# A change to a kernel

A Trainium2 kernel in raw Bass. Each change is traced through the code before it is run; then its result is given, and at the end why.

## The inputs

From the reference program:

~~~python
kernel_name = 'mk_macaron_d2_jaxref_r8_d034b1'
~~~

The reference program's inputs, by name, type and shape:

~~~text
L0_attn_x: float32 [8, 256, 128]
L0_attn_Wqkv: float32 [384, 128]
L0_attn_Wproj: float32 [128, 128]
L0_attn_bproj: float32 [128]
L0_ffn_norm_g: float32 [128]
L0_ffn_norm_b: float32 [128]
L0_ffn_slot_g: float32 [128]
L0_ffn_slot_b: float32 [128]
L0_ffn_scale: float32 [1]
L0_ffn_slot_embeds: float32 [16, 64, 128]
L0_ffn_Wg: float32 [16, 128, 256]
L0_ffn_bg: float32 [16, 256]
L0_ffn_Wu: float32 [16, 128, 256]
L0_ffn_bu: float32 [16, 256]
L0_ffn_Wd: float32 [16, 256, 128]
L0_ffn_bd: float32 [16, 128]
L1_attn_Wq: float32 [128, 128]
L1_attn_Wk: float32 [128, 128]
L1_attn_Wv: float32 [128, 128]
L1_attn_Wo: float32 [128, 128]
L1_attn_bo: float32 [128]
L1_attn_proj: float32 [16, 32, 8]
L1_ffn_w1_w: float32 [512, 128]
L1_ffn_w1_s: float32 [512]
L1_ffn_w2_w: float32 [512, 128]
L1_ffn_w2_s: float32 [512]
L1_ffn_h1_w: float32 [512, 512]
L1_ffn_h1_s: float32 [512]
L1_ffn_h2_w: float32 [512, 512]
L1_ffn_h2_s: float32 [512]
L1_ffn_w3_w: float32 [128, 512]
L1_ffn_w3_s: float32 [128]
~~~

## The kernel

This version passes the check below. Parts that the changes do not touch are left out, as marked.

~~~python
from contextlib import ExitStack
import concourse.bass as bass
import concourse.mybir as mybir
import numpy as np
ALU = mybir.AluOpType
ACT = mybir.ActivationFunctionType
F32 = mybir.dt.float32
F32R = mybir.dt.float32r
AX_X = mybir.AxisListType.X
P = 128
BATCHES, SEQ, D = 8, 256, 128
TILES = BATCHES * SEQ // P
# ... lines 13 to 17 left out
HEADS, HD = 16, 8
FEAT = 32
HF = HEADS * FEAT
FG = HF // P
# ... lines 22 to 28 left out
ATT_EPS = 1e-6
QK_SCALE = HD ** -0.5
# ... lines 31 to 45 left out
def as32(ap):
    return ap.bitcast(F32)
def build(nc, ins, out, stages=("m0", "la", "m1", "f0", "fa", "f1")):
    ffns = [st for st in stages if st in ("f0", "f1")]
    before = dict(zip(stages, ("init",) + tuple(stages[:-1])))
    with ExitStack() as ctx:
        def sb(name, shape, dtype=F32, scope=ctx):
            return scope.enter_context(nc.sbuf_tensor(name, shape, dtype))
        sems = {}
        def sem(name):
            stage, _, what = name.partition("_")
            if stage in TOTALS and what != "x":
                name = f"{stage[0]}_{what}"
            if name not in sems:
                sems[name] = ctx.enter_context(nc.semaphore(name))
            return sems[name]
# ... lines 62 to 65 left out
        def plain(eng, value):
            if isinstance(value, int):
# ... lines 68 to 71 left out
        def reached(name, value, eng=None):
            value = value + earlier(name)
            return sem(name), value if eng is None else plain(eng, value)
        def due(value):
            return not isinstance(value, int) or value > 0
        class Steps:
            def __init__(self, name, base=0):
                self.sem, self.n = sem(name), base + earlier(name)
            def step(self):
                self.n = self.n + 1
                return 1
        x = sb("x", [P, TILES, D])
        moments = sb("moments", [P, TILES, 2])
        ident = sb("ident", [P, P])
# ... lines 86 to 91 stand in the diff
        rstd = sb("rstd", [P, 2, 8])
        z_in = sb("z_in", [P, 2, PER, D])
        bproj_bc = sb("bproj_bc", [P, D])
# ... lines 95 to 100 left out
        proj_bd = sb("proj_bd", [P, HF])
# ... lines 102 to 135 left out
        se_r = sb("se_r", [P, 2, ST], F32, moe2)
        moe3 = ExitStack()
        comb = sb("comb", [P, BATCHES, ST, SEQ], F32, moe3)
# ... lines 139 to 145 stand in the diff
        la_o = sb("la_o", [P, 2, 2, SEQ], F32, la)
        la.close()
        moe2.close()
# ... lines 149 to 166 left out
        whole = sb("whole", [P, HK, CHUNK], F32, ffn)
        silu_out = sb("silu_out", [P, 2, CHUNK], F32, ffn)
        y_t = sb("y_t", [P, 2, CHUNK], F32, ffn)
# ... lines 170 to 176 stand in the diff
        fa_phit = sb("fa_phit", [P, 2, PER, FG, P], F32, fa)
        fa_vaug = sb("fa_vaug", [P, 2, PER, FG, VA], F32, fa)
        fa_kv = sb("fa_kv", [P, 2, FG, VA], F32, fa)
        fa_den = sb("fa_den", [P, 2, PER * HEADS], F32, fa)
        fa_o = sb("fa_o", [P, 2, PER, D], F32, fa)
        fa_ot = sb("fa_ot", [P, 2, SEQ], F32, fa)
        fa_y = sb("fa_y", [P, 2, PER, D], F32, fa)
        fa.close()
        l1.close()
        ps = ctx.enter_context(nc.psum_tensor("ps", [P, 8, 512], F32))
        block = ctx.enter_context(nc.Block())
        def batch(b):
            return bass.ds(b * PER, PER) if not isinstance(b, int) else slice(b * PER, b * PER + PER)
        def looped(eng, step, first, last):
            pairs = (last - first) // 2
            with eng.Fori(0, pairs) as it:
                step(it * 2 + first, it + (first // 2), 1)
                step(it * 2 + (first + 1), it + (first + 1) // 2, 0)
        def all_batches(eng, step):
            step(0, 0, 0)
            looped(eng, step, 1, BATCHES - 1)
            step(BATCHES - 1, (BATCHES - 1) // 2, 1)
        def store_slots(copy, j, p, k):
# ... lines 200 to 255 left out
        def _(pool):
# ... lines 257 to 259 left out
            def slot_scale():
                pool.wait_ge(sem("se_moments"), ST)
                go = Steps("se_scale")
                pool.tensor_scalar(se_r[:, 0, :], se_stat[:, :, 7], LN_EPS, None, ALU.add).then_inc(go.sem, go.step())
                pool.wait_ge(go.sem, go.n)
                pool.tensor_tensor(se_r[:, 1, :], se_r[:, 0, :], half_power[:, 0:ST], ALU.pow).then_inc(go.sem, go.step())
            def norm(st, b, p):
                moe_ln = st[0] == "m"
                key = "m" if moe_ln else "a"
                pool.wait_ge(*reached(f"{before[st]}_x", b + 1, pool))
                go = Steps(f"{st}_pool", b * LN_STEPS[key])
                var = moments[:, batch(b), 1]
                r = rstd[:, p, :]
                pool.tensor_tensor(r[:, 0:2], var, eps2[:], ALU.add).then_inc(go.sem, go.step())
                pool.wait_ge(go.sem, plain(pool, go.n))
                pool.tensor_tensor(r[:, 2:4], r[:, 0:2], half_power[:, 0:2], ALU.pow).then_inc(go.sem, go.step())
                pool.wait_ge(go.sem, plain(pool, go.n))
                scale = r[:, 2:4]
                if moe_ln:
                    pool.tensor_tensor(r[:, 4:6], scale, scale, ALU.mult).then_inc(go.sem, go.step())
                    pool.wait_ge(go.sem, plain(pool, go.n))
                    pool.tensor_tensor(r[:, 0:2], r[:, 4:6], var, ALU.mult).then_inc(go.sem, go.step())
                    pool.wait_ge(go.sem, plain(pool, go.n))
                    pool.tensor_scalar(r[:, 4:6], r[:, 0:2], LN_EPS, None, ALU.add).then_inc(go.sem, go.step())
                    pool.wait_ge(go.sem, plain(pool, go.n))
                    pool.tensor_tensor(r[:, 0:2], r[:, 4:6], half_power[:, 0:2], ALU.pow).then_inc(go.sem, go.step())
                    pool.wait_ge(go.sem, plain(pool, go.n))
                    pool.tensor_tensor(r[:, 6:8], r[:, 0:2], scale, ALU.mult).then_inc(go.sem, go.step())
                    pool.wait_ge(go.sem, plain(pool, go.n))
                    scale = r[:, 6:8]
                if due(b - 1):
                    pool.wait_ge(*reached(f"{st}_turned", b - 1, pool))
                if isinstance(b, int) and b == 0 and before[st] != "init":
                    pool.wait_ge(*reached(f"{before[st]}_turned", BATCHES, pool))
                pool.tensor_tensor(z_in[:, p], x[:, batch(b), :],
                                          moments[:, batch(b), 0:1].broadcast_to([P, PER, D]), ALU.subtract).then_inc(go.sem, go.step())
                pool.wait_ge(go.sem, plain(pool, go.n))
                pool.tensor_tensor(z_in[:, p], z_in[:, p], scale.unsqueeze(2).broadcast_to([P, PER, D]), ALU.mult).then_inc(go.sem, go.step())
                if moe_ln:
                    pool.wait_ge(go.sem, plain(pool, go.n))
                    pool.tensor_tensor(z_in[:, p], z_in[:, p],
                                              affine[:, 0:1, :].broadcast_to([P, PER, D]), ALU.mult).then_inc(go.sem, go.step())
                    pool.wait_ge(go.sem, plain(pool, go.n))
                    pool.tensor_tensor(z_in[:, p], z_in[:, p],
                                              affine[:, 1:2, :].broadcast_to([P, PER, D]), ALU.add).then_inc(go.sem, go.step())
            def moe_pool(st):
# ... lines 306 to 310 left out
                def slot_shifts(b, p):
# ... lines 312 to 315 left out
                    pool.tensor_tensor(shift_s[:, p], negmax_s[:, p, :], lnz_s[:, p, :], ALU.subtract).then_inc(go.sem, go.step())
# ... lines 317 to 319 left out
                    pool.tensor_tensor(shift_lo[:, p], shift_s[:, p], as32(shift_hi[:, p]), ALU.subtract).then_inc(go.sem, go.step())
# ... lines 321 to 327 left out
                def step(b, j, p, ahead=True):
                    if ahead:
                        norm(st, b + 2, p)
                    if ahead or isinstance(b, int) and b < BATCHES - 1:
                        slot_shifts(b + 1, 1 - p)
                    if ahead:
                        keep(b + 2, p)
                step(0, 0, 0)
                looped(pool, step, 1, BATCHES - 3)
                step(BATCHES - 3, 2, 1)
                step(BATCHES - 2, 3, 0, False)
                def low_weights(e, p):
                    pool.wait_ge(*reached(f"{st}_whi", e + 1, pool))
                    pool.tensor_tensor(wx_lo[:, p, :], wx[:, p, 0:2 * FE], as32(wx_hi[:, p, :]), ALU.subtract).then_inc(sem(f"{st}_wlo"), 1)
                def low_slots(e, t, p):
                    src = expert_io[:, t + 1, p * CHUNK:p * CHUNK + CHUNK] if isinstance(t, int) else \
                        expert_io[:, bass.ds(t + 1, 1), p * CHUNK:p * CHUNK + CHUNK].rearrange("p a n -> p (a n)")
                    pool.wait_ge(*reached(f"{st}_eshi", e + 1, pool))
                    pool.tensor_tensor(es_lo[:, p, :], src, as32(es_hi[:, p, :]), ALU.subtract).then_inc(sem(f"{st}_eslo"), 1)
                low_weights(0, 0)
                low_weights(1, 1)
                low_slots(0, 0, 0)
                low_slots(1, 0, 1)
                with pool.Fori(1, ST) as t:
# ... lines 352 to 357 stand in the diff
                    moe_pool(st)
                elif st in ("f0", "f1"):
                    for b in range(BATCHES):
                        if b == 4 and st == ffns[0]:
                            if before[st] != "init":
                                pool.wait_ge(sem(f"{before[st]}_x"), BATCHES)
                            pool.wait_ge(sem("ld_ffw"), 16)
                            for n, part in enumerate((slice(H1, H2), slice(H2, ffw.shape[1]))):
                                pool.tensor_scalar(ffw_hi[:, part], ffw[:, part], 1.0, None, ALU.mult).then_inc(sem("deep_w"), 1)
# ... lines 367 to 372 stand in the diff
        def _(pe):
            def turn(dst, src):
                return pe.transpose(dst, src, ident[:])
            def three(dst, a_hi, a_lo, b_hi, b_lo, start, stop):
                pe.matmul(dst, a_hi, b_lo, start=start, stop=False, skip_group_check=True)
                pe.matmul(dst, a_lo, b_hi, start=False, stop=False, skip_group_check=True)
                return pe.matmul(dst, a_hi, b_hi, start=False, stop=stop, skip_group_check=True)
# ... lines 380 to 385 left out
            def moe_tensor(st):
                def tokens(b, p):
                    if due(b * 2):
                        pe.wait_ge(*reached(f"{st}_copied", b * 2))
                    turn_batch(st, b, p, 4)
                def rows(b, p, i):
                    pe.wait_ge(*reached(f"{st}_zthi", b + 1))
                    pe.wait_ge(*reached(f"{st}_ztlo", b + 1))
                    if i == 0 and due(b - 1):
                        pe.wait_ge(*reached(f"{st}_slots_a", b - 1))
                        pe.wait_ge(*reached(f"{st}_slots_b", b - 1))
                    elif i == 1 and due(b * 2):
                        pe.wait_ge(*reached(f"{st}_sub", b * 2))
                    for h in range(2):
                        cut = slice(h * 512, h * 512 + 512)
# ... lines 401 to 403 left out
                def columns(b, p, ks):
                    for k in ks:
                        if due((b - 1) * 4 + (k + 1)):
                            pe.wait_ge(*reached(f"{st}_comb", (b - 1) * 4 + (k + 1)))
                        for h in range(2):
                            t = 2 * k + h
                            cut = slice(t * P, t * P + P)
# ... lines 411 to 413 left out
                def spread(b, p):
                    pe.wait_ge(*reached(f"{st}_shift", b * 3 + 3))
                    pe.wait_ge(*reached(f"{st}_ztlo", min(b + 2, BATCHES) if isinstance(b, int) else b + 2))
# ... lines 417 to 456 left out
                def step(b, j, p, ahead=True, last=False):
                    if not last:
                        rows(b + 1, 1 - p, 0)
                        columns(b + 1, 1 - p, range(4))
                        rows(b + 1, 1 - p, 1)
                    slots(b, p)
                    if ahead:
                        tokens(b + 2, p)
                    if not last:
                        shift(b + 1, 1 - p)
                        spread(b + 1, 1 - p)
# ... lines 468 to 507 left out
                def combine(b, j, p):
                    pe.wait_ge(*reached(f"{st}_staged_a", b + 1))
                    pe.wait_ge(*reached(f"{st}_staged_b", b + 1))
                    if due(b - 1):
                        pe.wait_ge(*reached(f"{st}_x", b - 1))
                    for i in range(PER):
                        for t in range(ST):
                            w = logits[:, p].rearrange("p i (t n) -> p (i t) n", t=ST // PER)
                            mm = pe.matmul(ps[:, 2 * p + i, 0:OW - 1], w[:, t, i * P:i * P + P],
                                           expert_io[:, t, b * OW:b * OW + OW - 1] if isinstance(b, int) else
# ... lines 518 to 523 left out
                all_batches(pe, combine)
            def linear_attention_tensor(st):
                def tokens(b, p):
                    turn_batch(st, b, p, 4 * p + 2)
                def first(b, p):
# ... lines 529 to 535 stand in the diff
                                       start=True, stop=True)
                    mm.then_inc(sem(f"{st}_qkp"), 1)
                    if due(b - 1):
                        pe.wait_ge(*reached(f"{st}_kv", b * 2 - 2))
                    for i in range(PER):
                        mm = pe.matmul(ps[:, B + 1, i * P:i * P + P], la_zt[:, p, i * P:i * P + P], wqkv[:, 2 * D:3 * D],
                                       start=True, stop=True)
                    mm.then_inc(sem(f"{st}_vp"), 1)
                def sums(b, p):
                    B = 4 * p
                    pe.wait_ge(*reached(f"{st}_v", b + 1))
                    pe.wait_ge(*reached(f"{st}_qk", b + 1))
                    for i in range(PER):
                        mm = pe.matmul(ps[:, B + 1, SEQ:SEQ + D + 1], la_qk[:, p, SEQ + i * P:SEQ + i * P + P],
                                       la_v[:, p, i, :], start=i == 0, stop=i == PER - 1)
# ... lines 551 to 564 stand in the diff
                    mm.then_inc(sem(f"{st}_yp"), 1)
                def step(b, j, p):
                    more = not (isinstance(b, int) and b == BATCHES - 1)
# ... lines 568 to 578 stand in the diff
                project(BATCHES - 1, 1)
            def ffn_tensor(st):
                def tokens(c, q):
                    if due(c - 1):
                        pe.wait_ge(*reached(f"{st}_gelu", c // 2 * 4 * HK - HK))
                    turn_batch(st, 2 * c, 0, 6 + q)
                    turn_batch(st, 2 * c + 1, 1, 6 + q, SEQ)
                def gated(c, q, os):
# ... lines 587 to 589 left out
                    for o in os:
                        r = o % 2
                        for which in range(2):
# ... lines 593 to 595 left out
                            elif n >= 2:
                                pe.wait_ge(*reached(f"{st}_silu" if which == 0 else f"{st}_mixed", n - 1))
                            w = slice(which * HID + o * P, which * HID + o * P + P)
                            three(ps[:, 2 * r + which, :], ffw_hi[:, w], ffw_lo[:, w], fz_hi[:, q, :], fz_lo[:, q, :], True, True)\
# ... lines 600 to 644 left out
                first = st == ffns[0]
                if not first:
                    low_parts = pe.value_load(split_w[:], min_val=0, max_val=1)
                for j in range(CHUNKS // 2 + 1):
# ... lines 649 to 660 left out
                    if c < CHUNKS:
                        gated(c + 1, 1, range(HK))
                        if j == 0 and first:
# ... lines 664 to 676 left out
            def favor_tensor(st):
                def tokens(b, p):
                    turn_batch(st, b, p, 1)
# ... lines 680 to 683 left out
                    mm.then_inc(sem(f"{st}_qktp"), 1)
                def values(b, p):
                    for i in range(PER):
# ... lines 687 to 697 stand in the diff
                    if due(b * 5):
                        pe.wait_ge(*reached(f"{st}_maxs", b * 5))
                    for a in range(4):
# ... lines 701 to 703 left out
                def sums(b, p):
# ... lines 705 to 711 left out
                    if due(b):
# ... lines 713 to 734 left out
                def step(b, j, p, ahead=True, last=False):
                    if not last:
                        products(b + 1, 1 - p)
                    sums(b, p)
                    if ahead:
                        tokens(b + 2, p)
                        queries(b + 2, p)
                    outputs(b, p)
                    if ahead:
                        values(b + 2, p)
                    project(b, p)
# ... lines 746 to 754 stand in the diff
                step(BATCHES - 3, 2, 1)
                step(BATCHES - 2, 3, 0, False)
                step(BATCHES - 1, 3, 1, False, True)
            pe.wait_ge(sem("ld_const"), 16)
            for st in stages:
                if before[st] != "init":
                    pe.wait_ge(sem(f"{before[st]}_x"), BATCHES)
                if st == "la" or before[st] == "init" and st != "m0":
                    pe.wait_ge(sem("ld_w"), 16 * 12)
                {"m": moe_tensor, "l": linear_attention_tensor, "f": ffn_tensor}[st[0]](st) if st != "fa" else favor_tensor(st)
        @block.scalar
        def _(act):
            def moe_scalar(st):
                def tokens(b, p):
                    act.wait_ge(*reached(f"{st}_turned", b + 1))
                    act.copy(zt_hi[:, p, :], ps[:, 4, 0:SEQ]).then_inc(sem(f"{st}_zthi"), 1)
                def copies(b, p, i):
                    if i == 0 and due(b - 1):
                        act.wait_ge(*reached(f"{st}_slots", b - 1))
                    act.wait_ge(*reached(f"{st}_rows", b * 2 + (i + 1)))
                    act.copy(logits[:, p, i, :], ps[:, 6 - 2 * i:8 - 2 * i, :].rearrange("p h n -> p (h n)"))\
                        .then_inc(sem(f"{st}_copied"), 1)
                def sums(b, p, ks):
                    for k in ks:
                        act.wait_ge(*reached(f"{st}_maxs", b * 4 + (k + 1)))
                        if due(b * 4 + (k - 1)):
                            act.wait_ge(*reached(f"{st}_zs", b * 4 + (k - 1)))
                        for h in range(2):
                            t = 2 * k + h
                            last = act.activation(junk[:, 2 * (k % 2) + h, :], ps[:, k, h * SEQ:h * SEQ + SEQ], ACT.Exp,
                                                  bias=negmax_s[:, p, t:t + 1], accum_out=zsum_s[:, p, t:t + 1])
# ... lines 786 to 789 left out
                def dispatch(b, p):
                    for i in range(PER):
                        act.wait_ge(*reached(f"{st}_sub", b * 2 + (i + 1)))
                        act.activation(logits[:, p, i, :], logits[:, p, i, :], ACT.Exp).then_inc(sem(f"{st}_disp"), 1)
                def weights(b, p):
                    for k in range(4):
                        act.wait_ge(*reached(f"{st}_shifted", b * 4 + (k + 1)))
                        dst = comb[:, b, 2 * k:2 * k + 2, :] if isinstance(b, int) else comb[:, bass.ds(b, 1), 2 * k:2 * k + 2, :].rearrange("p a t n -> p (a t) n")
                        act.activation(dst, ps[:, k, :].rearrange("p (t n) -> p t n", t=2), ACT.Exp).then_inc(sem(f"{st}_comb"), 1)
                def slots_out(b, j, p):
                    act.wait_ge(*reached(f"{st}_slots", b + 1))
                    store_slots(act.copy, j, p, 0).then_inc(sem(f"{st}_slots_a"), 1)
                def weights_of(e, t, p):
# ... lines 803 to 805 left out
                    act.copy(wx_hi[:, p, :], wx[:, p, 0:2 * FE]).then_inc(sem(f"{st}_whi"), 1)
                def slots_of(e, t, p):
                    src = expert_io[:, t + 1, p * CHUNK:p * CHUNK + CHUNK] if isinstance(t, int) else \
                        expert_io[:, bass.ds(t + 1, 1), p * CHUNK:p * CHUNK + CHUNK].rearrange("p a n -> p (a n)")
                    act.copy(es_hi[:, p, :], src).then_inc(sem(f"{st}_eshi"), 1)
                act.preload_act_table_set("natural_log_exp_and_others")
                tokens(0, 0)
# ... lines 813 to 819 left out
                tokens(1, 1)
                weights(0, 0)
                def step(b, j, p, ahead=True, last=False):
                    if not last:
                        copies(b + 1, 1 - p, 0)
                    dispatch(b, p)
                    if last:
                        act.preload_act_table(ACT.Gelu)
                    if not last:
                        sums(b + 1, 1 - p, (0, 1))
# ... lines 830 to 838 stand in the diff
                looped(act, step, 1, BATCHES - 3)
                step(BATCHES - 3, 2, 1)
                step(BATCHES - 2, 3, 0, False)
# ... lines 842 to 844 left out
                def gelus(e, p):
                    for f in range(2):
                        act.wait_ge(*reached(f"{st}_gate", e * 2 + (f + 1)))
                        if due((e - 1) * 2 + (f + 1)):
                            act.wait_ge(*reached(f"{st}_h", (e - 1) * 2 + (f + 1)))
                        bias = bgu[:, 0, e, f:f + 1] if isinstance(e, int) else bgu[:, 0, bass.ds(e, 1), f]
                        act.activation(gate[:, f, :], ps[:, f, :], ACT.Gelu, bias=bias).then_inc(sem(f"{st}_gelu"), 1)
                def expert(e, t, p, ahead=True):
                    gelus(e, p)
                    if ahead:
# ... lines 855 to 868 left out
                def stage(b, j, p):
                    if due((b - 1) * 2):
                        act.wait_ge(*reached(f"{st}_combined", (b - 1) * 2))
                    src = comb[:, b, 0:ST // 2, :] if isinstance(b, int) else comb[:, bass.ds(b, 1), 0:ST // 2, :].rearrange("p a t n -> p (a t) n")
                    act.copy(logits[:, p, 0, :].rearrange("p (t n) -> p t n", t=ST // 2), src).then_inc(sem(f"{st}_staged_a"), 1)
                all_batches(act, stage)
            def linear_attention_scalar(st):
                def first(b, p):
# ... lines 877 to 888 stand in the diff
                    act.copy(fz_hi[:, q, :], ps[:, 6 + q, :]).then_inc(sem(f"{st}_zthi"), 1)
                def silus(c, q, os):
                    for o in os:
# ... lines 892 to 899 left out
                def high(n):
                    c, o = n // HK, n % HK
                    act.wait_ge(*reached(f"{st}_mixed", n + 1))
                    act.copy(even_hi[:, c % 2, o, :], whole[:, o, :]).then_inc(sem(f"{st}_mixhi"), 1)
# ... lines 904 to 910 left out
                def scaled(c, q):
# ... lines 912 to 914 left out
                    act.mul(y_t[:, q, :], ps[:, 4 + q, :], w3_s[:, 1:2]).then_inc(sem(f"{st}_yt"), 1)
                if st == ffns[0]:
                    act.wait_ge(sem("ld_ffw"), 16)
                    for part in (slice(0, W12), slice(W12, H1)):
                        act.copy(ffw_hi[:, part], ffw[:, part]).then_inc(sem("first_w_hi"), 1)
                for j in range(CHUNKS // 2 + 1):
                    c = 2 * j
                    if c < CHUNKS:
                        tokens(c, 0)
# ... lines 924 to 926 left out
                    if c < CHUNKS:
                        silus(c, 0, (0, 1))
                        tokens(c + 1, 1)
# ... lines 930 to 933 left out
                        if j == 0 and st == ffns[0]:
                            act.wait_ge(sem("deep_w"), 4)
                            act.wait_ge(sem("first_w_lo"), 2)
                            act.activation(ffw[:, W12:], as32(ffw_lo[:, W12:]), ACT.Abs, accum_out=low_sum[:, 0:1]).then_inc(sem("low_sum"), 1)
                        gelus(j, 1, 1)
                        gelus(j, 2, 0)
                        gelus(j, 2, 1)
            def favor_scalar(st):
                def tokens(b, p):
# ... lines 943 to 949 stand in the diff
                    act.copy(fa_vaug[:, p, :, :, 0:VA - 4], ps[:, 3, 0:SEQ].rearrange("p (i g d) -> p i g d", i=PER, g=FG))\
                        .then_inc(sem(f"{st}_v"), 1)
                def exponentials(b, p, n):
                    act.wait_ge(*reached(f"{st}_sub", b * 4 + (2 * n + 2)))
                    phi = fa_phi[:, p, 2 - 2 * n:4 - 2 * n].rearrange("p a f -> p (a f)")
                    act.activation(phi, phi, ACT.Exp).then_inc(sem(f"{st}_exp"), 1)
                def turned(b, p):
                    for i in range(PER):
                        act.wait_ge(*reached(f"{st}_phitp", b * 2 + (i + 1)))
                        act.copy(fa_phit[:, p, i].rearrange("p g n -> p (g n)"), ps[:, i, :]).then_inc(sem(f"{st}_phit"), 1)
                def outputs(b, p):
                    act.wait_ge(*reached(f"{st}_otp", b + 1))
                    act.copy(fa_ot[:, p, :], ps[:, 0, 0:SEQ]).then_inc(sem(f"{st}_ot"), 1)
                def step(b, j, p, ahead=True, last=False):
                    turned(b, p)
                    if not last:
                        exponentials(b + 1, 1 - p, 0)
                    if ahead:
                        tokens(b + 2, p)
                    outputs(b, p)
                    if ahead:
                        values(b + 2, p)
# ... lines 972 to 983 stand in the diff
                step(BATCHES - 2, 3, 0, False)
                step(BATCHES - 1, 3, 1, False, True)
            for st in stages:
# ... lines 987 to 990 left out
                {"m": moe_scalar, "l": linear_attention_scalar, "f": ffn_scalar}[st[0]](st) if st != "fa" else favor_scalar(st)
        @block.vector
        def _(dve):
            def after(st, b):
                go = Steps(f"{st}_mom", b * 4)
                if due(b):
                    dve.wait_ge(*reached(f"{st}_x", b, dve))
                for i in range(PER):
                    src = x[:, b * PER + i, :] if isinstance(b, int) else x[:, bass.ds(b * PER + i, 1), :].rearrange("p a d -> p (a d)")
# ... lines 1000 to 1010 left out
            def moe_vector(st):
                def tokens(b, p):
                    dve.wait_ge(*reached(f"{st}_zthi", b + 1))
                    dve.tensor_tensor(zt_lo[:, p, :], ps[:, 4, 0:SEQ], as32(zt_hi[:, p, :]), ALU.subtract)\
                        .then_inc(sem(f"{st}_ztlo"), 1)
# ... lines 1016 to 1021 left out
                def max_s(b, p, ks):
                    for k in ks:
                        dve.wait_ge(*reached(f"{st}_columns", b * 4 + (k + 1)))
                        dve.tensor_reduce(negmax_s[:, p, 2 * k:2 * k + 2], ps[:, k, :].rearrange("p (t n) -> p t n", t=2),
                                          AX_X, ALU.max, negate=True).then_inc(sem(f"{st}_maxs"), 1)
                def subtract(b, p):
                    dve.wait_ge(*reached(f"{st}_spread", b + 1))
                    for i in range(PER):
                        dve.tensor_tensor(logits[:, p, i, :], logits[:, p, i, :],
                                          ps[:, 4:6, :].rearrange("p h n -> p (h n)"), ALU.add).then_inc(sem(f"{st}_sub"), 1)
                def slots_out(b, j, p):
                    dve.wait_ge(*reached(f"{st}_slots", b + 1))
                    store_slots(dve.tensor_copy, j, p, 1).then_inc(sem(f"{st}_slots_b"), 1)
                def swapped_slots():
# ... lines 1036 to 1040 left out
                    for h in range(2):
                        dve.tensor_tensor(swapped[1][:, :, 1 - h, :], pairs[:, :, h, :],
                                          as32(swapped[0][:, :, 1 - h, :]), ALU.subtract).then_inc(sem("se_ready"), 1)
# ... lines 1044 to 1053 left out
                def step(b, j, p, ahead=True, last=False):
                    subtract(b, p)
                    if not last:
                        max_n(b + 1, 1 - p, 0)
                        max_s(b + 1, 1 - p, range(4))
                        max_n(b + 1, 1 - p, 1)
                    slots_out(b, j, p)
                    if ahead:
                        tokens(b + 2, p)
# ... lines 1063 to 1067 left out
                def mix(e, p):
                    for f in range(2):
# ... lines 1070 to 1073 left out
                        bias = bgu[:, 1, e, f:f + 1] if isinstance(e, int) else bgu[:, 1, bass.ds(e, 1), f]
                        dve.scalar_tensor_tensor(hmid[:, p, f, :], ps[:, 2 + f, :], bias, gate[:, f, :], ALU.add, ALU.mult)\
                            .then_inc(sem(f"{st}_h"), 1)
                def outputs(e, t, p):
                    dve.wait_ge(*reached(f"{st}_down", e + 1))
                    for half in range(2):
# ... lines 1080 to 1082 left out
                        bias = bd_bc[rows, e:e + 1, :] if isinstance(e, int) else bd_bc[rows, bass.ds(e, 1), :]
                        dve.tensor_tensor(dst, ps[rows, 4 + p, :].rearrange("p (j o) -> p j o", o=D),
                                          bias.broadcast_to([64, BATCHES // 2, D]), ALU.add).then_inc(sem(f"{st}_eo"), 1)
                dve.wait_ge(sem("dve_two"), 1)
# ... lines 1087 to 1101 left out
                def stage(b, j, p):
                    if due((b - 1) * 2):
                        dve.wait_ge(*reached(f"{st}_combined", (b - 1) * 2))
                    src = comb[:, b, ST // 2:ST, :] if isinstance(b, int) else comb[:, bass.ds(b, 1), ST // 2:ST, :].rearrange("p a t n -> p (a t) n")
                    dve.tensor_copy(logits[:, p, 1, :].rearrange("p (t n) -> p t n", t=ST // 2), src).then_inc(sem(f"{st}_staged_b"), 1)
                def residual(b, j, p):
                    go = Steps(f"{st}_steps", b * 4)
# ... lines 1109 to 1112 left out
                    for i in range(PER):
                        tile = b * PER + i
                        xt = x[:, tile, :] if isinstance(b, int) else x[:, bass.ds(tile, 1), :].rearrange("p a d -> p (a d)")
                        dve.scalar_tensor_tensor(xt, ps[:, 2 * p + i, 0:D], zcol[:, p, i:i + 1], xt, ALU.mult, ALU.add).then_inc(go.sem, go.step())
# ... lines 1117 to 1119 left out
                def finish(b, j, p):
                    if not (isinstance(b, int) and b == BATCHES - 1):
                        stage(b + 1, None, 1 - p)
# ... lines 1123 to 1134 stand in the diff
                    dve.wait_ge(*reached(f"{st}_kvp", b + 1))
                    dve.tensor_tensor(la_kv[:, p, 0, :], ps[:, B + 1, SEQ:SEQ + D], headmask[:], ALU.mult).then_inc(sem(f"{st}_kv"), 1)
# ... lines 1137 to 1147 stand in the diff
                def residual(b, p):
                    go = Steps(f"{st}_added", b * 2)
                    dve.wait_ge(*reached(f"{st}_yp", b + 1))
                    tmp = la_o[:, p, 1, :].rearrange("p (i d) -> p i d", i=PER)
                    dve.tensor_tensor(tmp, ps[:, 4 * p + 2, SEQ:2 * SEQ].rearrange("p (i d) -> p i d", i=PER),
                                      bproj_bc[:].unsqueeze(1).broadcast_to([P, PER, D]), ALU.add).then_inc(go.sem, go.step())
                    dve.wait_ge(go.sem, go.n)
                    xb = x[:, batch(b), :]
                    dve.tensor_tensor(xb, xb, tmp, ALU.add).then_inc(go.sem, go.step())
                    dve.wait_ge(go.sem, plain(dve, go.n))
                    after(st, b)
# ... lines 1159 to 1173 stand in the diff
            def ffn_vector(st):
                def tokens(c, q):
                    dve.wait_ge(*reached(f"{st}_zthi", c + 1))
                    dve.tensor_tensor(fz_lo[:, q, :], ps[:, 6 + q, :], as32(fz_hi[:, q, :]), ALU.subtract).then_inc(sem(f"{st}_ztlo"), 1)
                def low(hi, lo, o):
                    dve.tensor_tensor(lo[:, o, :], whole[:, o, :], as32(hi[:, o, :]), ALU.subtract).then_inc(sem(f"{st}_lo"), 1)
# ... lines 1180 to 1191 left out
                def low_mixed(n):
                    dve.wait_ge(*reached(f"{st}_mixhi", n + 1))
                    low(even_hi[:, n // HK % 2], even_lo[:, n // HK % 2], n % HK)
# ... lines 1195 to 1211 left out
                if st == ffns[0]:
                    for n, part in enumerate((slice(0, W12), slice(W12, H1))):
                        dve.wait_ge(sem("first_w_hi"), n + 1)
                        dve.tensor_tensor(ffw_lo[:, part], ffw[:, part], as32(ffw_hi[:, part]), ALU.subtract).then_inc(sem("first_w_lo"), 1)
# ... lines 1216 to 1241 left out
            def favor_vector(st):
# ... lines 1243 to 1249 left out
                def shifts(b, p):
# ... lines 1251 to 1254 left out
                    dve.tensor_tensor(cc[:, 1, :], ps[:, 3, NORMS:NORMS + 4 * HEADS], cc[:, 0, :], ALU.add).then_inc(go.sem, go.step())
                def subtract(b, p, n):
                    dve.wait_ge(*reached(f"{st}_maxs", b * 5 + 5))
                    for a in (2 - 2 * n, 3 - 2 * n):
                        dve.tensor_tensor(fa_phi[:, p, a, :].rearrange("p (h m) -> p h m", m=FEAT),
                                          ps[:, 4 + a, :].rearrange("p (h m) -> p h m", m=FEAT),
                                          fa_c[:, p, 1, a * HEADS:a * HEADS + HEADS].unsqueeze(2).broadcast_to([P, HEADS, FEAT]),
                                          ALU.subtract).then_inc(sem(f"{st}_sub"), 1)
                def guards(b, p):
                    for n in range(2):
                        dve.wait_ge(*reached(f"{st}_exp", b * 2 + (n + 1)))
                        phi = fa_phi[:, p, 2 - 2 * n:4 - 2 * n].rearrange("p a f -> p (a f)")
                        dve.tensor_scalar(phi, phi, ATT_EPS, None, ALU.add).then_inc(sem(f"{st}_phi"), 1)
# ... lines 1268 to 1271 left out
                def divide(b, p):
# ... lines 1273 to 1275 left out
                    den = fa_den[:, p, :].rearrange("p (i g h) -> p i g h", i=PER, g=FG)
                    dve.tensor_scalar(den, num[:, :, :, VA - 4:VA], ATT_EPS * FEAT, None, ALU.add).then_inc(go.sem, go.step())
# ... lines 1278 to 1280 left out
                    for i in range(PER):
                        last = dve.tensor_tensor(fa_o[:, p, i, :].rearrange("p (g h d) -> p g h d", g=FG, h=4),
                                                 num[:, i, :, 0:VA - 4].rearrange("p g (h d) -> p g h d", h=4),
                                                 den[:, i].unsqueeze(3).broadcast_to([P, FG, 4, HD]), ALU.mult)
                    last.then_inc(sem(f"{st}_o"), 1)
                def residual(b, p):
                    dve.wait_ge(*reached(f"{st}_yp", b + 1))
                    dve.tensor_tensor(fa_y[:, p], ps[:, 0, SEQ:2 * SEQ].rearrange("p (i d) -> p i d", i=PER),
                                      bo_bc[:].unsqueeze(1).broadcast_to([P, PER, D]), ALU.add).then_inc(sem(f"{st}_yout"), 1)
                    dve.wait_ge(*reached(f"{st}_yout", b + 1))
                    xb = x[:, batch(b), :]
                    go = Steps(f"{st}_steps", b * 3 + 2)
                    dve.tensor_tensor(xb, xb, fa_y[:, p], ALU.add).then_inc(go.sem, go.step())
                    dve.wait_ge(go.sem, plain(dve, go.n))
                    after(st, b)
                def step(b, j, p):
                    more = not (isinstance(b, int) and b == BATCHES - 1)
                    guards(b, p)
                    if more:
                        maxima(b + 1, 1 - p)
                    sums(b, p)
                    if more:
                        shifts(b + 1, 1 - p)
                        subtract(b + 1, 1 - p, 0)
                    divide(b, p)
                    if more:
# ... lines 1307 to 1318 stand in the diff
            moments_of((0, 1))
            if "m0" in stages:
                dve.wait_ge(sem("ld_se"), 32)
                go = Steps("se_steps")
# ... lines 1323 to 1330 left out
            if "m0" in stages:
                dve.wait_ge(sem("se_scale"), 2)
                dve.wait_ge(sem("se_moments"), ST)
                for t in range(ST):
                    row = logits[:, 1, 0, t * D:t * D + D]
                    dve.tensor_scalar(row, row, se_stat[:, t, 6:7], se_r[:, 1, t:t + 1], ALU.subtract, ALU.mult).then_inc(sem("se_norm"), 1)
                flat = logits[:, 0, 0, :]
                for k in range(2):
                    dve.wait_ge(sem("se_turned"), 4 * k + 4)
                    dve.tensor_scalar(flat[:, k * 512:k * 512 + 512], ps[:, k, :], cols[:, 3:4], cols[:, 4:5], ALU.mult, ALU.add).then_inc(go.sem, go.step())
# ... lines 1341 to 1343 left out
                dve.tensor_tensor(se_lo[:, 0, :], flat, as32(se_hi[:, 0, :]), ALU.subtract).then_inc(sem("se_ready"), 1)
# ... lines 1345 to 1399 left out
~~~

## The check

Each version is built for the chip and then run in the instruction-level simulator with its race detector on. The run must end, and the outputs must be finite and agree with the reference within bounds. A version can fail by a data race, a semaphore race, a deadlock, NaN or inf, wrong values, a read of memory that it has not written, or a refusal by the build. The simulator fills memory that was never written with NaN and refuses most reads of bytes that still belong to an earlier tile.

## Change 1, to the kernel above

~~~diff
--- before.py
+++ after.py
@@ -86,6 +86,7 @@
         ident_r = sb("ident_r", [P, P], F32R)
         half_power = sb("half_power", [P, 16])
         eps2 = sb("eps2", [P, PER])
+        guard = sb("guard", [P, 1])
         two = sb("two", [P, 2 * BATCHES])
         fresh = sb("fresh", [P, PER, 2])
         bn6 = sb("bn6", [P, 4, 6])
@@ -139,7 +140,8 @@
         moe3.close()
         la = ExitStack()
         la_zt = sb("la_zt", [P, 2, SEQ], F32, la)
-        la_min = sb("la_min", [P, 2, 2 * SEQ], F32, la)
+        la_exp = sb("la_exp", [P, 2, 2 * SEQ], F32, la)
+        la_relu = sb("la_relu", [P, 2, 2 * SEQ], F32, la)
         la_qk = sb("la_qk", [P, 2, 2 * SEQ], F32, la)
         la_v = sb("la_v", [P, 2, PER, D + 1], F32, la)
         la_kv = sb("la_kv", [P, 2, 2, D], F32, la)
@@ -170,7 +172,11 @@
         ffn.close()
         fa = ExitStack()
         fa_zt = sb("fa_zt", [P, 2, SEQ], F32, fa)
-        fa_qkt = sb("fa_qkt", [P, 2, 2, SEQ], F32, fa)
+        fa_qkt = sb("fa_qkt", [P, 2, 2 * SEQ], F32, fa)
+        fa_qkt_hi = sb("fa_qkt_hi", [P, 2, 2 * SEQ], F32R, fa)
+        fa_qkt_lo = sb("fa_qkt_lo", [P, 2, 2 * SEQ], F32R, fa)
+        proj_hi = sb("proj_hi", [P, HF], F32R, fa)
+        proj_lo = sb("proj_lo", [P, HF], F32R, fa)
         fa_sq = sb("fa_sq", [P, 2, 2 * SEQ], F32, fa)
         fa_c = sb("fa_c", [P, 2, 2, 4 * HEADS], F32, fa)
         fa_phi = sb("fa_phi", [P, 2, 4, HF], F32, fa)
@@ -352,6 +358,22 @@
                     for p in range(2):
                         low_weights(t * 2 + p, p)
                         low_slots(t * 2 + p, t, p)
+            def favor_pool(st):
+                def low(b, p):
+                    pool.wait_ge(*reached(f"{st}_qkthi", b + 1, pool))
+                    pool.wait_ge(*reached(f"{st}_qkt", b + 1, pool))
+                    pool.tensor_tensor(fa_qkt_lo[:, p], fa_qkt[:, p], as32(fa_qkt_hi[:, p]), ALU.subtract).then_inc(sem(f"{st}_qktlo"), 1)
+                def step(b, j, p, ahead=True):
+                    if ahead:
+                        norm(st, b + 2, p)
+                    low(b + 1, 1 - p)
+                norm(st, 0, 0)
+                norm(st, 1, 1)
+                low(0, 0)
+                step(0, 0, 0)
+                looped(pool, step, 1, BATCHES - 3)
+                step(BATCHES - 3, 2, 1)
+                step(BATCHES - 2, 3, 0, False)
             for st in stages:
                 if st[0] == "m":
                     pool.wait_ge(sem("ld_affine"), 16)
@@ -367,6 +389,8 @@
                                 pool.wait_ge(sem("deep_w"), 2 * n + 1)
                                 pool.tensor_tensor(ffw_lo[:, part], ffw[:, part], as32(ffw_hi[:, part]), ALU.subtract).then_inc(sem("deep_w"), 1)
                         norm(st, b, b % 2)
+                elif st == "fa":
+                    favor_pool(st)
                 else:
                     all_batches(pool, lambda b, j, p: norm(st, b, p))
         @block.tensor
@@ -529,7 +553,7 @@
                     B = 4 * p
                     pe.wait_ge(*reached(f"{st}_zt", b + 1))
                     if due(b - 1):
-                        pe.wait_ge(*reached(f"{st}_qk", b - 1))
+                        pe.wait_ge(*reached(f"{st}_relu", b - 1))
                     pe.matmul(ps[:, B, 0:SEQ], wqkv[:, 0:D], la_zt[:, p, :], start=True, stop=True)
                     for i in range(PER):
                         mm = pe.matmul(ps[:, B, SEQ + i * P:SEQ + i * P + P], la_zt[:, p, i * P:i * P + P], wqkv[:, D:2 * D],
@@ -551,14 +575,14 @@
                     mm.then_inc(sem(f"{st}_kvp"), 1)
                 def outputs(b, p):
                     pe.wait_ge(*reached(f"{st}_kv", b * 2 + 2))
-                    if due(b * 3 - 3):
-                        pe.wait_ge(*reached(f"{st}_steps", b * 3 - 3))
+                    if due(b * 2 - 2):
+                        pe.wait_ge(*reached(f"{st}_steps", b * 2 - 2))
                     for k in range(2):
                         mm = pe.matmul(ps[:, 4 * p + 3, k * SEQ:k * SEQ + SEQ], la_kv[:, p, k, :], la_qk[:, p, 0:SEQ],
                                        start=True, stop=True)
                     mm.then_inc(sem(f"{st}_op"), 1)
                 def project(b, p):
-                    pe.wait_ge(*reached(f"{st}_steps", b * 3 + 3))
+                    pe.wait_ge(*reached(f"{st}_steps", b * 2 + 2))
                     for i in range(PER):
                         mm = pe.matmul(ps[:, 4 * p + 2, SEQ + i * P:SEQ + i * P + P], la_o[:, p, 0, i * P:i * P + P], wproj[:],
                                        start=True, stop=True)
@@ -568,11 +592,11 @@
                     if more:
                         tokens(b + 1, 1 - p)
                     sums(b, p)
-                    if more:
-                        first(b + 1, 1 - p)
                     if due(b):
                         project(b - 1, 1 - p)
                     outputs(b, p)
+                    if more:
+                        first(b + 1, 1 - p)
                 tokens(0, 0)
                 first(0, 0)
                 all_batches(pe, step)
@@ -687,11 +711,12 @@
                         mm = pe.matmul(ps[:, 3, i * P:i * P + P], fa_zt[:, p, i * P:i * P + P], fw[:, 2, :], start=True, stop=True)
                     mm.then_inc(sem(f"{st}_vp"), 1)
                 def products(b, p):
-                    pe.wait_ge(*reached(f"{st}_qkt", b + 1))
+                    pe.wait_ge(*reached(f"{st}_qktlo", b + 1))
                     for n, a in enumerate((2, 3, 0, 1)):
                         if due((b - 1) * 4 + n + 1):
                             pe.wait_ge(*reached(f"{st}_sub", (b - 1) * 4 + (n + 1)))
-                        pe.matmul(ps[:, 4 + a, :], fa_qkt[:, p, a // 2, a % 2 * P:a % 2 * P + P], proj_bd[:], start=True, stop=True)\
+                        cut = slice(a * P, a * P + P)
+                        three(ps[:, 4 + a, :], fa_qkt_hi[:, p, cut], fa_qkt_lo[:, p, cut], proj_hi[:], proj_lo[:], True, True)\
                             .then_inc(sem(f"{st}_xw"), 1)
                     pe.wait_ge(*reached(f"{st}_sq", b + 1))
                     pe.wait_ge(*reached(f"{st}_v", b + 1))
@@ -746,9 +771,11 @@
                 tokens(0, 0)
                 queries(0, 0)
                 values(0, 0)
+                pe.wait_ge(sem("proj_lo"), 1)
                 products(0, 0)
                 tokens(1, 1)
                 queries(1, 1)
+                pe.wait_ge(*reached(f"{st}_maxs", 5))
                 values(1, 1)
                 step(0, 0, 0)
                 looped(pe, step, 1, BATCHES - 3)
@@ -830,9 +857,9 @@
                         copies(b + 1, 1 - p, 1)
                         sums(b + 1, 1 - p, (2, 3))
                         logs(b + 1, 1 - p)
-                    slots_out(b, j, p)
                     if ahead:
                         tokens(b + 2, p)
+                    slots_out(b, j, p)
                     if not last:
                         weights(b + 1, 1 - p)
                 step(0, 0, 0)
@@ -877,12 +904,21 @@
                     B = 4 * p
                     act.wait_ge(*reached(f"{st}_turned", b + 1))
                     act.copy(la_zt[:, p, :], ps[:, B + 2, 0:SEQ]).then_inc(sem(f"{st}_zt"), 1)
+                    act.wait_ge(*reached(f"{st}_qkp", b + 1))
+                    act.activation(la_exp[:, p, :], ps[:, B, :], ACT.Exp).then_inc(sem(f"{st}_exp"), 1)
+                    act.activation(la_relu[:, p, :], ps[:, B, :], ACT.Relu).then_inc(sem(f"{st}_relu"), 1)
                     act.wait_ge(*reached(f"{st}_vp", b + 1))
                     act.copy(la_v[:, p, :, 0:D], ps[:, B + 1, 0:SEQ].rearrange("p (i d) -> p i d", i=PER)).then_inc(sem(f"{st}_v"), 1)
-                    act.wait_ge(*reached(f"{st}_min", b + 1))
-                    act.activation(la_min[:, p, :], la_min[:, p, :], ACT.Exp).then_inc(sem(f"{st}_exp"), 1)
+                def denominators(b, p):
+                    act.wait_ge(*reached(f"{st}_op", b + 1))
+                    act.activation(la_o[:, p, 1, :], ps[:, 4 * p + 3, SEQ:2 * SEQ], ACT.Identity, bias=guard[:]).then_inc(sem(f"{st}_den"), 1)
+                def step(b, j, p):
+                    if not (isinstance(b, int) and b == BATCHES - 1):
+                        first(b + 1, 1 - p)
+                    denominators(b, p)
                 act.wait_ge(*reached(f"{st}_vones", 1))
-                all_batches(act, lambda b, j, p: first(b, p))
+                first(0, 0)
+                all_batches(act, step)
             def ffn_scalar(st):
                 def tokens(c, q):
                     act.wait_ge(*reached(f"{st}_turned", 2 * c + 2))
@@ -943,7 +979,8 @@
                     act.wait_ge(*reached(f"{st}_turned", b + 1))
                     act.copy(fa_zt[:, p, :], ps[:, 1, 0:SEQ]).then_inc(sem(f"{st}_zt"), 1)
                     act.wait_ge(*reached(f"{st}_qktp", b + 1))
-                    act.mul(fa_qkt[:, p].rearrange("p k n -> p (k n)"), ps[:, 1, :], QK_SCALE).then_inc(sem(f"{st}_qkt"), 1)
+                    act.mul(fa_qkt_hi[:, p], ps[:, 1, :], QK_SCALE).then_inc(sem(f"{st}_qkthi"), 1)
+                    act.mul(fa_qkt[:, p], ps[:, 1, :], QK_SCALE).then_inc(sem(f"{st}_qkt"), 1)
                 def values(b, p):
                     act.activation(fa_sq[:, p, :], ps[:, 1, :], ACT.Square, scale=QK_SCALE * 0.5 ** 0.5).then_inc(sem(f"{st}_sq"), 1)
                     act.wait_ge(*reached(f"{st}_vp", b + 1))
@@ -972,12 +1009,13 @@
                     if not last:
                         exponentials(b + 1, 1 - p, 1)
                 act.wait_ge(*reached(f"{st}_vones", 1))
+                act.copy(proj_hi[:], proj_bd[:]).then_inc(sem("proj_hi"), 1)
                 tokens(0, 0)
                 values(0, 0)
+                tokens(1, 1)
+                values(1, 1)
                 exponentials(0, 0, 0)
                 exponentials(0, 0, 1)
-                tokens(1, 1)
-                values(1, 1)
                 step(0, 0, 0)
                 looped(act, step, 1, BATCHES - 3)
                 step(BATCHES - 3, 2, 1)
@@ -1123,12 +1161,10 @@
                     residual(b, j, p)
                 all_batches(dve, finish)
             def linear_attention_vector(st):
-                def minima(b, p):
-                    dve.wait_ge(*reached(f"{st}_qkp", b + 1))
-                    dve.tensor_scalar(la_min[:, p, :], ps[:, 4 * p, :], 0.0, None, ALU.min).then_inc(sem(f"{st}_min"), 1)
                 def features(b, p):
                     dve.wait_ge(*reached(f"{st}_exp", b + 1))
-                    dve.scalar_tensor_tensor(la_qk[:, p, :], ps[:, 4 * p, :], 0.0, la_min[:, p, :], ALU.max, ALU.add)\
+                    dve.wait_ge(*reached(f"{st}_relu", b + 1))
+                    dve.scalar_tensor_tensor(la_qk[:, p, :], la_exp[:, p, :], 1.0, la_relu[:, p, :], ALU.min, ALU.add)\
                         .then_inc(sem(f"{st}_qk"), 1)
                 def sums(b, p):
                     B = 4 * p
@@ -1137,11 +1173,9 @@
                     dve.tensor_scalar(la_kv[:, p, 1, :], headmask[:], ps[:, B + 1, SEQ + D:SEQ + D + 1], None, ALU.mult)\
                         .then_inc(sem(f"{st}_kv"), 1)
                 def divide(b, p):
-                    go = Steps(f"{st}_steps", b * 3)
+                    go = Steps(f"{st}_steps", b * 2)
                     den = la_o[:, p, 1, :]
-                    dve.wait_ge(*reached(f"{st}_op", b + 1))
-                    dve.tensor_scalar(den, ps[:, 4 * p + 3, SEQ:2 * SEQ], ATT_EPS, None, ALU.add).then_inc(go.sem, go.step())
-                    dve.wait_ge(go.sem, go.n)
+                    dve.wait_ge(*reached(f"{st}_den", b + 1))
                     dve.reciprocal(den, den).then_inc(go.sem, go.step())
                     dve.wait_ge(go.sem, go.n)
                     dve.tensor_tensor(la_o[:, p, 0, :], ps[:, 4 * p + 3, 0:SEQ], den, ALU.mult).then_inc(go.sem, go.step())
@@ -1159,15 +1193,12 @@
                 def step(b, j, p):
                     more = not (isinstance(b, int) and b == BATCHES - 1)
                     sums(b, p)
-                    if more:
-                        minima(b + 1, 1 - p)
                     if due(b):
                         residual(b - 1, 1 - p)
                     if more:
                         features(b + 1, 1 - p)
                     divide(b, p)
                 dve.memset(la_v[:, :, :, D:D + 1], 1.0).then_inc(sem(f"{st}_vones"), 1)
-                minima(0, 0)
                 features(0, 0)
                 all_batches(dve, step)
                 residual(BATCHES - 1, 1)
@@ -1307,12 +1338,15 @@
                         subtract(b + 1, 1 - p, 1)
                     residual(b, p)
                 dve.memset(fa_vaug[:, :, :, :, VA - 4:VA], 1.0).then_inc(sem(f"{st}_vones"), 1)
+                dve.wait_ge(sem("proj_hi"), 1)
+                dve.tensor_tensor(proj_lo[:], proj_bd[:], as32(proj_hi[:]), ALU.subtract).then_inc(sem("proj_lo"), 1)
                 maxima(0, 0)
                 shifts(0, 0)
                 subtract(0, 0, 0)
                 subtract(0, 0, 1)
                 all_batches(dve, step)
             dve.memset(two[:], 2.0).then_inc(sem("dve_two"), 1)
+            dve.memset(guard[:], ATT_EPS).then_inc(sem("dve_two"), 1)
             dve.wait_ge(sem("ld_const"), 16)
             dve.tensor_copy(ident_r[:], ident[:]).then_inc(sem("dve_const"), 1)
             dve.wait_ge(sem("dve_const"), 1)
~~~

### Trace

1. Hunks in order.
 - New `guard` [P,1].
 - `la_min` becomes `la_exp` and `la_relu`.
 - `fa_qkt` is flattened; `fa_qkt_hi/lo` and `proj_hi/lo` (F32R) are new in scope `fa`.
 - New `favor_pool`: norms two batches ahead, `low` writes `fa_qkt_lo`, semaphores `qkthi`, `qkt`, `qktlo`.
 - PE `la`: `first` waits on `relu`, step counts go from 3 to 2 per batch, and `first(b+1)` moves behind `project(b-1)` and `outputs(b)`.
 - PE `fa`: products by `three`, waits on `proj_lo` and `maxs` 5.
 - ACT `m`: `tokens` before `slots_out`.
 - ACT `la`: exp and relu from bank B, `denominators` from bank 4p+3.
 - ACT `fa`: two `mul`s, the `proj_hi` copy, `tokens(1)`/`values(1)` earlier.
 - DVE `la`: `minima` gone, new `features`, shorter `divide`.
 - DVE `fa`: `proj_lo`. Preamble: `guard` memset on `dve_two`.

2. `guard`: ACT reads it in `denominators` with no wait on `dve_two` at 2. Is it written first? ACT passes `act.wait_ge(*reached(f"{st}_vones", 1))`, raised by a DVE memset queued after the `guard` memset. The Trainium skill, in its PSUM page, calls VectorE's queue strict FIFO. `denominators(0)` also needs `op`, which needs many DVE results. The wait `dve.wait_ge(sem("dve_two"), 1)` is on the incrementing engine itself, behind both memsets. Closed on the printed lines.

3. `la` arithmetic: `min(exp(x), 1) + relu(x)` equals the old `max(x,0) + exp(min(x,0))`. An exp overflow would need x above 88, which nothing suggests. The Identity bias supplies ATT_EPS. Values agree.

4. `la` step counts: `divide` now increments twice, base `b * 2`. `project(b)` waits `b*2+2`, after the multiply of batch b. `outputs(b)` waits `b*2-2`, batches through b-2, the previous owner of bank 4p+3. Consistent for b=0 (no wait), b=2 (2) and b=7 (12).

5. Could `la` deadlock? Middle trip b=3, p=1. PE: `tokens(4)`, `sums(3)` (needs `qk` 4 and `v` 4, from DVE step 2 and ACT step 2), `project(2)` (needs `steps` 6, from `divide(2)`, which needs `den` 3, from ACT step 2), `outputs(3)` (needs `kv` 8, from DVE `sums(3)`), `first(4)`. ACT step 3: `first(4)`, then `denominators(3)`. DVE step 3: `sums(3)`, `residual(2)`, `features(4)`, `divide(3)`. `features(4)` needs `exp` 5, from ACT after PE `first(4)`, which needs nothing later. The first trip (no project) and the last (no first) are shorter. No cycle.

6. Bank B in `la`: `first(b)` overwrites bank 4p of batch b-2 after `relu` reaches b-1; exp precedes relu on ACT, and DVE no longer reads the bank. Bank B+1 still waits on `kv` `b*2-2`. Bank 4p+3: ACT reads it before `den`, DVE after `den`. These are ordered.

7. Bank B+2 in `la` holds two things: the transposes at 0:SEQ (`turn_batch(st, b, p, 4 * p + 2)`) and the projection at SEQ:2*SEQ (`ps[:, 4 * p + 2, SEQ + i * P:...]`). Does the moved `first` matter here? Take b=1, p=1. `tokens(2, 0)` writes bank 2, columns 0:256. ACT then runs `act.copy(la_zt[:, p, :], ps[:, B + 2, 0:SEQ])` with p=0: a read of bank 2, raising `zt` to 3. `project(0, 0)` writes bank 2, columns 256:512, the same bank on all quadrants.

8. Which line orders that copy against `project(0)`? Before the change PE issued `first(2,0)` ahead of `project(0,0)`, and `first` begins with `pe.wait_ge(*reached(f"{st}_zt", b + 1))`, that is `zt` 3: the copy was complete. After the change `project(0)` comes ahead of that wait. Its own wait is `steps` 2, from `divide(0)`, which follows `den` 1. ACT raises `den` 1 at the end of step 0, before it begins `first(2)` in step 1, so `steps` 2 says nothing of the copy. `sums(1)` waits on `v` 2 from `first(1)` on ACT and on `qk` 2 from DVE's `features(1)` behind it, again earlier. No wait between `tokens(2)` and `project(0)` covers `zt` 3.

9. Can they overlap in time? If the Pool norm delays `tokens(2)`, `divide(0)` is already done and `qk` 2 is ready. Then `turned` 3 releases the copy while PE runs the two `sums(1)` matmuls and goes straight to `project(0)`. The ACT read and the PE write of bank 2 are then concurrent. The PSUM page of the Trainium skill states that TensorE writing and ScalarE reading one bank and quadrant collide even at disjoint columns. The same holds at every b from 1 to 6: b=2 has `project(1)` on bank 6 against the copy of batch 3.

10. A second pair follows. `residual(b-1)` on DVE reads bank 4(1-p)+2 after `yp`, also without a tie to ACT's copy of batch b+1. Two different readers of one bank collide as well by that page.

11. Does the `fa` part hold? PE `values(1)` writes bank 3 at 0:SEQ while DVE `shifts(0)` reads bank 3 at NORMS. ACT's earlier `tokens(1)` removed the old order, and the added `pe.wait_ge(*reached(f"{st}_maxs", 5))` restores it, since `subtract` treats `b*5+5` as the end of `shifts`. That wait guards disjoint columns of one bank, exactly the kind that step 8 lost.

12. `favor_pool`: norms 0, 1, then 2 to 7; lows 0 to 7; parities match. ACT's overwrite of `fa_qkt[p]` for b+2 waits on `qktp`, queued behind `products(b)`, which waited on `qktlo` b+1. `low(b+2)` follows the same chain. `proj_hi` is written after `vones`, `proj_lo` after `proj_hi`, and PE waits on `proj_lo`. A load wait for `proj_bd` is PE's in `la`, which ACT follows transitively, if `ld_w` covers it; that line is left out. F32R operands match the use of `three` in the ffn.

13. ACT `m` swap: `tokens(b+2)` needs `turned` b+3. PE issues it after `slots(b)` and waits on `copied` of b+1, already issued by ACT, and on the Pool norm. Bank 4 is touched as before, and `slots_out` is needed only later, by `rows` and by the experts. No cycle. How `store_slots` picks banks is left out.

14. Weighing: counts, values and waits agree apart from bank 4p+2 in `la`, where ACT's `la_zt` copy of batch b+1 and PE's `project(b-1)` are unordered from b=1. Nothing certain precedes it. The forecast is a PSUM bank conflict reported as a data race; the remaining doubt is whether the detector works by bank or only by overlapping bytes.

Verdict before the run: it fails with a data race (chance of passing: 20 in 100).

### Result

The version failed with a data race.

~~~text
PsumBankConflict: PSUM bank conflict (core 0): PE WRITE(ps) and the earlier Activation READ(ps) both use PSUM bank 2, partitions 0-31, and nothing orders them: the earlier instruction is Activation instruction #242 and engine PE is only synchronized with Activation instructions through #241.
Prior Instruction I-6647 : ACT TensorCopy wait:S[la_turned]>=R[Activation_tmp_6644] out=[dt.float32@la_zt_set:[[512, 128], [1, 256]]] in=[dt.float32@ps_set+1024:[[4096, 128], [1, 256]]]  update:S[la_zt]++1
Current Instruction I-2502 :  PE Matmult wait:S[la_steps]>=R[PE_tmp_2499] out=[dt.float32@ps_set+1280:[[4096, 128], [1, 128]]] in=[dt.float32@wproj_set:[[128, 128], [1, 128]], dt.float32@la_o_set:[[1024, 128], [1, 128]]] start_tensor_calc=True stop_tensor_calc=True tile_size=(128, 128) tile_position=(0, 0) 
~~~

## Trying a fix

Steps 7 to 9 found this fault: the message's ACT `la_zt` copy and PE matmul into `ps` are that pair on bank 2, and `la_steps` cannot cover Activation #242. A repair can bring `zt` `b + 2` ahead of `project(b - 1)`; a wait there keeps the new order and closes step 10.

~~~diff
--- before.py
+++ after.py
@@ -594,4 +594,6 @@
                     sums(b, p)
                     if due(b):
+                        if more:
+                            pe.wait_ge(*reached(f"{st}_zt", b + 2))
                         project(b - 1, 1 - p)
                     outputs(b, p)
~~~

The copy needs only `tokens(b + 1)` and ACT's `denominators(b - 1)`, whose `outputs(b - 1)` PE has already issued, so the wait cannot deadlock. At b=7 no new copy exists, and `first(7)` waited for `zt` 8. `residual(b - 1)` follows through `yp`. No count or space changes. The remaining risk is a second fault in `fa`, which had not yet been reached and rests partly on left-out lines; a pass is likelier. Chance of passing: 80 in 100.

The patched version passed the check.

The pass confirms that the wait orders the copy ahead of `project(b - 1)`, and the forecast's feared fault in `fa` did not show; the patched version was not run on a chip. The patch cures the fault and keeps the moved `first`. It gives up the overlap of the copy with `project(b - 1)` and, behind it on PE's queue, `outputs(b)`.

## Why change 1 failed

Deciding rule, in the Trainium skill's PSUM page: two engines in one bank and quadrant must be ordered even at disjoint columns. Before the change, `first(b + 1, 1 - p)` stood ahead of `project(b - 1, 1 - p)`, and its opening `zt` wait covered the copy.

A run on a chip could go wrong: the page measures TensorE writing against ScalarE reading as `PSUM_COLLISION`, status 1004, with mostly wrong data for the reader, when the two overlap. This kernel on a chip: not run.

The trace in hindsight. The trace's forecast was right. Steps 7 and 8 decided it, and both hold.

The result settles step 14's doubt: the checker works by bank, since the reported columns are disjoint.

Step 10's second pair, DVE `residual(b-1)` against the same copy, was not reported. The patched version lacks it: the `zt` wait now precedes the projection that raises `yp`, on which `residual` waits.

Step 12 rested on the left-out `ld_w` load, step 13 on the left-out `store_slots`, and step 11's disjoint columns on the unprinted value of `NORMS`. The pass reports no fault at any of these places, but it tested none of those hunks alone.

To carry over. When a block is moved later on one engine's queue, list the waits it takes with it, and check each instruction that now runs before them against the accesses those waits covered. Where the two touch the same bytes and at least one writes, or two engines use one PSUM bank and quadrant even at disjoint columns, something else must still order the pair.
